# Four-layer network: two attention layers, a state-space layer, an expert layer

A Trainium2 kernel in raw Bass, and a series of changes to it. Each change is traced through the code, then its result is given.

Each engine has a `Lane`, a queue of closures built in Python order; every marked instruction raises the lane's semaphore by one and returns a token, and later instructions wait on such tokens. Each `dma` name has one semaphore that grows by 16 per transfer, and a `Ring` keeps for every buffer the tokens that free it. Layer 2 walks `halves`, 32 entries over `b`, `g` and `c4`, and `merge` interleaves the steps of `main` for one half with `prep` for the next, `conv_x` for the next group and `final` for the half before. `final` adds each group's projected output into `X`. `barrier` makes all lanes wait for the last marks of the four compute lanes before memory is laid out anew.

## The inputs

The reference program's inputs, by name, type and shape:

~~~text
L0_attn_x: float32 [2, 1024, 256]
L0_attn_Wq: float32 [256, 256]
L0_attn_Wk: float32 [256, 256]
L0_attn_Wv: float32 [256, 256]
L0_attn_Wo: float32 [256, 256]
L0_ffn_w_gate_up: float32 [2048, 256]
L0_ffn_w_down: float32 [256, 1024]
L1_attn_Wq: float32 [2048, 256]
L1_attn_Wk: float32 [512, 256]
L1_attn_Wv: float32 [512, 256]
L1_attn_Wo: float32 [256, 2048]
L1_attn_Wkc: float32 [32, 128]
L1_attn_Wgslc: float32 [16, 256]
L1_attn_Wgswa: float32 [16, 256]
L1_ffn_w_gate: float32 [1024, 256]
L1_ffn_w_up: float32 [1024, 256]
L1_ffn_w_down: float32 [256, 1024]
L2_attn_W_in: float32 [256, 4640]
L2_attn_b_in: float32 [4640]
L2_attn_conv_w: float32 [2560, 4]
L2_attn_conv_b: float32 [2560]
L2_attn_A_log: float32 [32]
L2_attn_D_param: float32 [32]
L2_attn_dt_bias: float32 [32]
L2_attn_norm_w: float32 [2048]
L2_attn_W_out: float32 [2048, 256]
L2_attn_b_out: float32 [256]
L2_attn_mup_vector: float32 [4640]
L2_ffn_w1: float32 [704, 256]
L2_ffn_w2: float32 [704, 256]
L2_ffn_w3: float32 [256, 704]
L3_attn_Ws: float32 [256, 32]
L3_attn_Wa: float32 [256, 32]
L3_attn_Wo: float32 [256, 256]
L3_attn_bo: float32 [256]
L3_ffn_router_w: float32 [256, 16]
L3_ffn_W1: float32 [16, 256, 512]
L3_ffn_W2: float32 [16, 512, 256]
~~~

## The kernel

This version passes the check below. Parts that the changes do not touch are left out, as marked.

~~~python
import numpy as np
from contextlib import ExitStack
import concourse.bass as bass
from concourse import mybir
F32 = mybir.dt.float32
U32 = mybir.dt.uint32
I32 = mybir.dt.int32
F32R = mybir.dt.float32r
ALU = mybir.AluOpType
ACT = mybir.ActivationFunctionType
AX = mybir.AxisListType
T = 2048
NT = 16
D = 256
NEG = -1.0e30
X0, XNT0, CONST0, WA0, WF0, WK0, EX0, END = 0, 4096, 8192, 9216, 22224, 28672, 52000, 53200
EW0 = END - 14 * 2048
R0 = END - 24832
SLOTS = (2 * T + 16 * 127) // 128
class Lane:
    def __init__(self, name, sem):
        self.name, self.sem, self.count, self.seen, self.queue = name, sem, 0, {}, []
    def wait(self, tokens):
        for sem, value in tokens:
            if value > self.seen.get(id(sem), 0):
                self.seen[id(sem)] = value
                self.queue.append(lambda e, s=sem, v=value: e.wait_ge(s, v))
    def __call__(self, f, *tokens, mark=True):
        self.wait(flat(tokens))
        if not mark:
            self.queue.append(f)
            return None
        self.count += 1
        self.queue.append(lambda e, s=self.sem: f(e).then_inc(s, 1))
        return (self.sem, self.count)
    def last(self):
        return (self.sem, self.count)
def flat(tokens):
    for t in tokens:
        if t is None:
            continue
        if isinstance(t, list):
            yield from flat(t)
        else:
            yield t
class Ring:
    def __init__(self, bufs):
        self.bufs, self.free, self.at = bufs, [[] for _ in bufs], -1
    def take(self):
        self.at = (self.at + 1) % len(self.bufs)
        return self.at, self.bufs[self.at], self.free[self.at]
    def done(self, i, *tokens):
        self.free[i] = list(flat(tokens))
class Banks:
    def __init__(self, view, n):
        self.view, self.n, self.free, self.at = view, n, [[] for _ in range(n)], 0
    def take(self, two=True):
        w = 2 if two else 1
        self.at += self.at % w
        i = self.at % self.n
        self.at = i + w
        at = slice(i, i + w)
        return at, self.view[:, i * 512:(i + w) * 512], [self.free[j] for j in range(i, i + w)]
    def done(self, at, *tokens):
        for j in range(at.start, at.stop):
            self.free[j] = list(flat(tokens))
class Net:
    def __init__(self, nc, ctx, ins, outs):
        self.nc, self.ins, self.outs = nc, ins, outs
        with nc.sbuf_tensor("whole", [128, END], F32) as self.whole:
            pass
        self.front = ctx.enter_context(nc.sbuf_tensor("front", [128, R0], F32))
        with nc.sbuf_tensor("back", [128, END - R0], F32) as self.back:
            pass
        self.rounded = ctx.enter_context(nc.sbuf_tensor("rounded", [128, END - R0], F32R))
        self.PS = ctx.enter_context(nc.psum_tensor("ps", [128, 8, 512], F32))
        mk = lambda n: ctx.enter_context(nc.semaphore(n))
        self.pe = Lane("pe", mk("s_pe"))
        self.act = Lane("act", mk("s_act"))
        self.dve = Lane("dve", mk("s_dve"))
        self.pool = Lane("pool", mk("s_pool"))
        self.sp = Lane("sp", mk("s_sp"))
        self.mk = mk
        self.dsem = {}
        self.later = []
        self.xg = nc.dram_tensor("xg", (SLOTS * 128, 256), F32, kind="Internal").ap()
        self.yg = nc.dram_tensor("yg", (SLOTS * 128, 256), F32, kind="Internal").ap()
    def sbr(self, at, *shape):
        return self.view(self.rounded, at - R0, shape)
    def sbw(self, at, *shape):
        return self.view(self.whole, at, shape)
    def sb(self, at, *shape):
        if at >= R0:
            return self.view(self.back, at - R0, shape)
        return self.view(self.front, at, shape)
    def view(self, tensor, at, shape):
        n = int(np.prod(shape))
        assert 0 <= at and at + n <= tensor.shape[1]
        v = tensor[:, at:at + n]
        if len(shape) == 2:
            v = v.rearrange("p (a b) -> p a b", a=shape[0])
        elif len(shape) == 3:
            v = v.rearrange("p (a b c) -> p a b c", a=shape[0], b=shape[1])
        return v
    def dma(self, name, out, in_, *tokens, lane=None):
        if name not in self.dsem:
            self.dsem[name] = [self.mk("d_" + name), 0]
        s = self.dsem[name]
        s[1] += 16
        (lane or self.sp)(lambda e, sem=s[0]: e.dma_start(out, in_).then_inc(sem, 16), *tokens, mark=False)
        return (s[0], s[1])
    def barrier(self):
        lanes = [self.pe, self.act, self.dve, self.pool]
        marks = [l.last() for l in lanes]
        for l in lanes + [self.sp]:
            l.wait(marks)
# ... lines 117 to 136 left out
    def norm(self, X, XNT, XN=None, work=WK0):
# ... lines 138 to 143 left out
        for i in range(NT):
            t = dve(lambda e, i=i: e.bn_stats(st[:, i, :], X[:, i, :]))
            t = dve(lambda e, i=i: e.bn_aggr(mv[:, i, :], st[:, i, :]), t)
        t = act(lambda e: e.activation(sd, mv[:, :, 1], ACT.Sqrt, bias=self.eps), t)
        trs = dve(lambda e: e.reciprocal(sd, sd), t)
        tl = []
        tm = self.dve.last()
        for i0 in range(0, NT, 4):
            pend = []
            (b0, p0, f0), (b1, p1, f1) = ps.take(), ps.take()
            for i in range(i0, i0 + 4):
# ... lines 155 to 158 left out
                t = dve(lambda e, i=i, xn=xn: e.tensor_scalar(xn, X[:, i, :], mv[:, i, 0:1], sd[:, i:i + 1],
                                                              ALU.subtract, ALU.mult), trs, tm, fr)
                for c, (p, f) in enumerate(((p0, f0), (p1, f1))):
                    t2 = pe(lambda e, p=p, xn=xn, c=c, j=i - i0: e.transpose(
                        p[:, j * 128:j * 128 + 128], xn[:, c * 128:c * 128 + 128], self.ident), t, f)
# ... lines 164 to 171 left out
    def flush(self):
        for f in self.later:
            f()
        self.later = []
    def proj(self, ps, lhsT, rhs, n, nk, *tokens):
        for k in range(nk):
            t = self.pe(lambda e, k=k, a=lhsT(k), b=rhs(k): e.matmul(ps, a, b, start=(k == 0), stop=(k == nk - 1)),
                        *tokens, mark=(k == nk - 1))
        return t
    def project_add(self, X, first, n, ring, lhsT, rhs, nk, *tokens):
        for i in range(0, n, 2):
            pi, p, pf = ring.take()
            for j in range(2):
                t = self.proj(p[:, j * 256:j * 256 + 256], lambda k: lhsT(i + j, k), rhs, 256, nk, pf, *tokens)
            x = X[:, first + i:first + i + 2, :]
            t2 = self.dve(lambda e, p=p, x=x: e.tensor_tensor(x, x, p.rearrange("p (a b) -> p a b", a=2), ALU.add), t)
            ring.done(pi, t2)
        return t
    def ffn(self, X, XNT, nf, wg, wu, wd, rows, gate, work, tw, out_scale=None):
# ... lines 191 to 195 left out
        H = Ring([self.sb(work + 1536 + 512 * nf * i, nf, 512) for i in range(2)])
# ... lines 197 to 214 left out
        def down(tt, hi, h, th):
            t = self.project_add(X, tt * 4, 4, d_r, lambda i, k: h[:rows(k), k, i * 128:i * 128 + 128],
                                 lambda k: wd(k)[:rows(k), :], nf, th, tw)
            H.done(hi, t)
# ... lines 219 to 225 left out
    def attend(self, units, nh, work, score, scale, pscale, pv, rings, npt=4, after=None):
        pe, act, dve, pool = self.pe, self.act, self.dve, self.pool
        s_r, t_r = rings
        PB = [self.sb(work + nh * 1024 * i, nh, 1024) for i in range(2)]
# ... lines 230 to 233 left out
        def scores(n, u, h):
# ... lines 235 to 250 left out
            P = PB[n % 2]
# ... lines 252 to 256 left out
            def finish(t=t):
                t = dve(lambda e: e.reciprocal(st[:, 2, h:h + 1], st[:, 1, h:h + 1]), t)
                r = 2
                if g is not None:
                    t = dve(lambda e: e.tensor_tensor(st[:, 3, h:h + 1], g, st[:, 2, h:h + 1], ALU.mult), t)
                    r = 3
                return (dve if h == nh - 1 else pool)(lambda e: e.tensor_scalar(
                    P[:, h, :nk], P[:, h, :nk], st[:, r, h:h + 1], 1.0, ALU.mult, ALU.mult), t)
            g = pscale(u, h)
            return finish
        def blocks(n, u, tp):
            qt = u[-1]
            P = PB[n % 2]
# ... lines 270 to 286 left out
            def mul(j):
                pi, PT, t2 = pts[j]
                t = pv(u, j, PT, t2)
                PTr.done(pi, t)
# ... lines 291 to 320 left out
    def layer0(self, X, XNT):
        pe, act, dve, pool = self.pe, self.act, self.dve, self.pool
        I = self.ins
# ... lines 324 to 336 left out
        Q = self.sb(WK0, 4, 1024)
        Kt = self.sb(WK0 + 4096, 1024)
        V = self.sb(WK0 + 5120, 8, 16, 32)
# ... lines 340 to 347 left out
        def make_qk(b, ht):
            free = state.get("qfree")
            done = []
            for tt in range(2):
                tok = slice(b * 1024 + tt * 512, b * 1024 + tt * 512 + 512)
                o = slice(tt * 512, tt * 512 + 512)
                W = slice(ht * 128, ht * 128 + 128)
# ... lines 355 to 372 left out
        def make_v(b):
            for i in range(8):
                oi, o, of = t_r.take()
                tok = slice(b * 1024 + i * 128, b * 1024 + i * 128 + 128)
                t = self.proj(o[:, 0:256], lambda k: XNT[:, k, tok], lambda k: Wv[:, k, :], 256, 2, of, tw)
                t = act(lambda e, o=o, i=i: e.activation(V[:, i, :, 0:16],
                        o[:, 0:256].rearrange("p (h d) -> p h d", h=16), ACT.Copy), t, state.get("vfree"))
                t_r.done(oi, t)
            state["v"] = t
        cur = {}
        def score(u, h):
            b, ht, qt = u
            if (b, ht) not in state:
                make_qk(b, ht)
            return Q[:, h, qt * 128:qt * 128 + 128], lambda c0, c1: Kt[:, c0:c1], state[(b, ht)]
        def after_score(u, h, t):
            if u[-1] == 7 and h == 3:
                state["qfree"] = t
# ... lines 391 to 408 left out
        def out_proj(b):
            t = self.project_add(X, b * 8, 8, t_r, lambda i, k: aT[:, k, i * 128:i * 128 + 128],
                                 lambda k: Wo[:, k, :], 4, state["a"])
            state["afree"] = t
            if b == 0:
                make_v(1)
# ... lines 415 to 422 left out
    def layer1(self, X, XNT):
        pe, act, dve, pool = self.pe, self.act, self.dve, self.pool
        I = self.ins
# ... lines 426 to 440 left out
        Q = self.sb(WK0, 4, 1024)
        Kt = self.sb(WK0 + 4096, 1024)
        V = self.sb(WK0 + 5120, 8, 512)
        aT = self.sb(WK0 + 9216, 4, 1024)
        G = self.sb(WK0 + 13312, 16, 16)
# ... lines 446 to 485 left out
        def make_v(b):
            for i in range(8):
                oi, o, of = t_r.take()
                tok = slice(b * 1024 + i * 128, b * 1024 + i * 128 + 128)
                t = self.proj(o, lambda k: XNT[:, k, tok], lambda k: Wv[:, k, :], 512, 2, of, tw)
                t = act(lambda e, o=o, i=i: e.activation(V[:, i, :], o, ACT.Copy), t, state.get("vfree"))
                t_r.done(oi, t)
            state["v"] = t
        def score(u, h):
            b, g, qt = u
            if (b, g) not in state:
                make_qk(b, g)
            return Q[:, h, qt * 128:qt * 128 + 128], lambda c0, c1: Kt[:, c0:c1], state[(b, g)]
        def after_score(u, h, t):
            if u[-1] == 7 and h == 3:
                state["qfree"] = t
# ... lines 502 to 519 left out
        def out_proj(b, g):
            t = self.project_add(X, b * 8, 8, t_r, lambda i, k: aT[:, k, i * 128:i * 128 + 128],
                                 lambda k: Wo[:, g * 4 + k, :], 4, state["a"])
            state["afree"] = t
            if (b, g) == (0, 3):
                make_v(1)
# ... lines 526 to 534 left out
    def layer2(self, X, XNT):
        pe, act, dve, pool = self.pe, self.act, self.dve, self.pool
        I = self.ins
# ... lines 538 to 551 left out
        for dst, src in ((Win, "l2_win"), (Wout, "l2_wout"), (vec, "l2_vec"), (dv, "l2_dt"), (bout, "l2_bout")):
            tw = self.dma("w_a", dst, I[src])
        self.norm(X, XNT)
        for i in range(4):
            pool(lambda e, i=i: e.tensor_copy(ident4[:, i * 128:i * 128 + 128], self.ident))
        for i in range(NT):
            tx = pool(lambda e, i=i: e.tensor_tensor(X[:, i, :], X[:, i, :], bout, ALU.add), tw, dve.last())
        tbm = dve(lambda e: e.tensor_tensor(bm, bin_, mup, ALU.mult), tw)
        self.barrier()
        BC = self.sb(WK0, 4, 1024)
        BT = self.sb(WK0 + 4096, 8, 256)
        RAW = self.sb(WK0 + 6144, 2, 1032)
# ... lines 564 to 568 left out
        XD = self.sb(WK0 + 10256, 8, 256)
        LT = self.sb(WK0 + 12304, 4, 8, 128)
        Y = self.sb(WK0 + 16400, 2, 1024)
        CP = self.sb(WK0 + 18448, 1024)
        R = self.sb(WK0 + 19472, 2048)
# ... lines 574 to 585 left out
        W = [self.sb(WK0 + 512 * i, 16, 32) for i in range(6)]
# ... lines 587 to 624 left out
        for h in Hb.bufs:
            pool(lambda e, h=h: e.memset(h, 0.0))
        tpad = pool(lambda e: e.memset(RAW[:, :, 0:3], 0.0))
        self.barrier()
        def raw(col, tile, slot, b, *free):
            for tt in range(2):
                tok = slice(b * 1024 + tt * 512, b * 1024 + tt * 512 + 512)
                ai, p, af = aR.take()
                t = self.proj(p, lambda k: Win[:, k, col:col + 128], lambda k: XNT[:, k, tok], 512, 2, af)
                t = act(lambda e, p=p, tt=tt: e.activation(RAW[:, slot, 3 + tt * 512:3 + tt * 512 + 512], p,
                        ACT.Identity, scale=mup[:, tile:tile + 1], bias=bm[:, tile:tile + 1]), t, *free)
                aR.done(ai, t)
            return t
        def conv(slot, ct, dst, t, *free):
            t = pool(lambda e: e.tensor_scalar(dst, RAW[:, slot, 0:1024], cw[:, ct * 4:ct * 4 + 1], 1.0, ALU.mult,
                                               ALU.mult), t, *free)
            for k in range(1, 4):
                t = dve(lambda e, k=k: e.scalar_tensor_tensor(dst, RAW[:, slot, k:k + 1024],
                        cw[:, ct * 4 + k:ct * 4 + k + 1], dst, ALU.mult, ALU.add), t)
            return t, act(lambda e: e.activation(dst, dst, ACT.Silu, bias=cb[:, ct:ct + 1]), t)
        def merge(*lists):
            steps = [((i + 0.5) / len(l), n, f) for n, l in enumerate(lists) for i, f in enumerate(l)]
            for _, _, f in sorted(steps, key=lambda s: (s[0], s[1])):
                f()
        rfree = [None, None]
        last, S_ = {}, {}
        sg_t = {}
        def conv_bc(b):
            tbc = []
            for n in range(4):
                s = n % 2
                t = raw(4096 + n * 128, 32 + n, s, b, rfree[s])
                rfree[s], t = conv(s, 16 + n, BC[:, n, :], t, last.get("bc"))
                tbc.append(t)
            for c in range(8):
                bi, bp, bf = bR.take()
                for n in range(2):
                    t = pe(lambda e, n=n, bp=bp, c=c: e.transpose(bp[:, n * 128:n * 128 + 128],
                           BC[:, n, c * 128:c * 128 + 128], self.ident), tbc[n], bf)
                tbt = act(lambda e, bp=bp, c=c: e.activation(BT[:, c, :], bp[:, 0:256], ACT.Copy), t, last.get("bc"))
                bR.done(bi, tbt)
            S_["bc"], S_["bt"] = tbc, tbt
        def conv_x(b, g):
            XC = XCs[g % 2]
            out = []
            S_["xc", b, g] = tcx = []
            def one(s):
                tile = 2 * g + s
                t = raw(2048 + tile * 128, 16 + tile, s, b, rfree[s])
                S_["raw", s] = t
            def first(s):
                ct = 2 * g + s
                S_["cv", s] = pool(lambda e: e.tensor_scalar(XC[:, s, :], RAW[:, s, 0:1024], cw[:, ct * 4:ct * 4 + 1],
                                                             1.0, ALU.mult, ALU.mult), S_["raw", s],
                                   last.get(("xc", g % 2)))
            def tap(s, k):
                ct = 2 * g + s
                S_["cv", s] = dve(lambda e: e.scalar_tensor_tensor(XC[:, s, :], RAW[:, s, k:k + 1024],
                                  cw[:, ct * 4 + k:ct * 4 + k + 1], XC[:, s, :], ALU.mult, ALU.add), S_["cv", s])
                if k == 3:
                    rfree[s] = S_["cv", s]
                    tcx.append(act(lambda e: e.activation(XC[:, s, :], XC[:, s, :], ACT.Silu, bias=cb[:, ct:ct + 1]),
                                   S_["cv", s]))
            return [lambda: one(0), lambda: one(1), lambda: first(0), lambda: first(1)] + [
                lambda s=s, k=k: tap(s, k) for s in range(2) for k in (1, 2, 3)]
        def prep(b, g, c4):
            XC, tcx = XCs[g % 2], S_["xc", b, g]
            gg, ct = g % 4, 2 + g // 4
            o = slice(b * 1024 + c4 * 512, b * 1024 + c4 * 512 + 512)
            w5 = slice(c4 * 512, c4 * 512 + 512)
            out = []
            def load():
                q = slice(32 * gg, 32 * gg + 32)
                for r in range(4):
                    S_["crep"] = self.dma("crep%d" % c4, Crep[32 * r:32 * r + 32, w5], BC[q, ct, w5], S_["bc"],
                                          last.get(("crep", c4)))
                if c4 == 0:
                    gi, sg, gf = sel.take()
                    S_["sg"] = (gi, sg, pool(lambda e: e.tensor_copy(sg.rearrange("p (a b) -> p a b", a=4),
                        self.ident[:, 32 + 4 * g:36 + 4 * g].unsqueeze(2).broadcast_to([128, 4, 32])), gf))
            def scan(h):
                bi, bp, bf = bR.take()
                hh = 4 * g + h
                t = pe(lambda e: e.matmul(bp, self.ident[:, hh:hh + 1].broadcast_to([128, 128]), R[:, o], start=True,
                                          stop=True), bf)
                tl = dve(lambda e: e.tensor_tensor_scan(LT[:, h, c4 * 4:c4 * 4 + 4, :].rearrange("p a b -> p (a b)"),
                         bp, ident4, 0.0, ALU.mult, ALU.add), t, last.get(("main", c4)))
                bR.done(bi, tl)
                S_["tl", c4] = tl
            def cp():
                gi, sg, tsg = S_["sg"]
                tc = S_["crep"]
                bi, bp, bf = bR.take()
                t = pe(lambda e: e.matmul(bp, sg, R[:, o], start=True, stop=True), tsg, bf)
                sel.done(gi, t)
                dve(lambda e: e.tensor_copy(ach[:, c4 * 4:c4 * 4 + 4], bp[:, 127:512:128]), t, last.get(("main", c4)))
                tcp = dve(lambda e: e.tensor_tensor(CP[:, w5], Crep[:, w5], bp, ALU.mult), t, tc,
                          last.get(("main", c4)))
                bR.done(bi, tcp)
                last["crep", c4] = tcp
                S_["tcp", c4] = tcp
            def xd(c):
                bi, bp, bf = bR.take()
                for s in range(2):
                    t = pe(lambda e, s=s: e.transpose(bp[:, s * 128:s * 128 + 128], XC[:, s, c * 128:c * 128 + 128],
                                                      self.ident), tcx[s], bf)
                t = dve(lambda e: e.tensor_tensor(
                    XD[:, c, :].rearrange("p (h d) -> p h d", h=4), bp[:, 0:256].rearrange("p (h d) -> p h d", h=4),
                    dt[:, b * 8 + c, 4 * g:4 * g + 4].unsqueeze(2).broadcast_to([128, 4, 64]), ALU.mult), t,
                    last.get(("main", c4)))
                bR.done(bi, t)
                S_["txd", c] = t
            out = [load]
            for k in range(4):
                out += [lambda k=k: scan(k), lambda k=k: xd(4 * c4 + k)]
            return out + [cp]
        def main(b, g, c4):
            XC = XCs[g % 2]
            bt, ct = g // 4, 2 + g // 4
            q = slice(32 * (g % 4), 32 * (g % 4) + 32)
            L = {}
            def begin():
                L["y"] = [yR.take(), yR.take()]
                if c4 == 0:
                    S_["h"] = None
            def one(c):
                o = slice(c * 128, c * 128 + 128)
                di, bd, df = Bd.take()
                tl, tbt = S_["tl", c4], S_["bt"]
                tbd = dve(lambda e: e.tensor_tensor(bd, BT[:, c, 32 * g:32 * g + 32].unsqueeze(1).broadcast_to(
                    [128, 4, 32]), LT[:, :, c, 127:128].broadcast_to([128, 4, 32]), ALU.mult), tl, tbt, df)
                bi, bp, bf = bR.take()
                t = pe(lambda e: e.matmul(bp[:, 0:128], BC[q, bt, o], BC[q, ct, o], start=True, stop=True), bf,
                       S_["bc"])
                tm = dve(lambda e: e.tensor_tensor(LT[:, :, c, :], LT[:, :, c, :],
                         bp[:, 0:128].unsqueeze(1).broadcast_to([128, 4, 128]), ALU.mult), t, tbd)
                bR.done(bi, tm)
                L["tm", c] = tm
                if c < 7:
                    si, sp_, sf = sR.take()
                    for h in range(4):
                        tS = pe(lambda e, h=h: e.matmul(sp_[32 * h:32 * h + 32, :], bd[:, h, :],
                                XD[:, c, h * 64:h * 64 + 64], start=True, stop=True), tbd, S_["txd", c], sf,
                                mark=(h == 3))
                    Bd.done(di, tS)
                    L["s", c] = (si, sp_, tS)
                else:
                    Bd.done(di, tbd)
            def two(c):
                o = slice(c * 128, c * 128 + 128)
                w = slice((c % 4) * 128, (c % 4) * 128 + 128)
                hcur, tm, tcp = S_["h"], L["tm", c], S_["tcp", c4]
                for s in range(2):
                    y, yf = L["y"][s][1], L["y"][s][2]
                    if c > 0:
                        pe(lambda e, s=s, y=y: e.matmul(y[:, w], hcur[0][:, s * 128:s * 128 + 128], CP[:, o],
                           start=True, stop=True, skip_group_check=True), hcur[1], tcp, yf, mark=False)
                    for k in range(2):
                        h = 2 * s + k
                        t = pe(lambda e, h=h, k=k, y=y: e.matmul(y[64 * k:64 * k + 64, w],
                               XD[:, c, h * 64:h * 64 + 64], LT[:, h, c, :], start=(c == 0), stop=True,
                               skip_group_check=True), tm, S_["txd", c], yf, mark=(h == 3))
                if hcur:
                    Hb.done(hcur[2], t)
                if c < 7:
                    si, sp_, tS = L["s", c]
                    hi, hn, hf = Hb.take()
                    for h in range(4):
                        qq, cc = slice(32 * h, 32 * h + 32), slice(64 * h, 64 * h + 64)
                        if c == 0:
                            th = dve(lambda e, qq=qq, cc=cc: e.tensor_copy(hn[qq, cc], sp_[qq, :]), tS, hf)
                        else:
                            th = dve(lambda e, qq=qq, cc=cc: e.scalar_tensor_tensor(hn[qq, cc], hcur[0][qq, cc],
                                     ach[qq, c:c + 1], sp_[qq, :], ALU.mult, ALU.add), tS, hf, hcur[1])
                    sR.done(si, th)
                    S_["h"] = (hn, th, hi)
                L["t"] = last["main", c4] = t
            def gate(s):
                tile = 2 * g + s
                tok = slice(b * 1024 + c4 * 512, b * 1024 + c4 * 512 + 512)
                ai, p, af = aR.take()
                tz = self.proj(p, lambda k: Win[:, k, tile * 128:tile * 128 + 128], lambda k: XNT[:, k, tok], 512, 2,
                               af)
                zi, z, zf = Zr.take()
                tz = act(lambda e: e.activation(z, p, ACT.Silu, scale=mup[:, tile:tile + 1], bias=bm[:, tile:tile + 1]),
                         tz, zf)
                aR.done(ai, tz)
                L["z", s] = (zi, z, tz)
            def end(s):
# ... lines 814 to 816 left out
                yi, y, _ = L["y"][s]
                t1 = dve(lambda e: e.scalar_tensor_tensor(Y[:, s, w5], XC[:, s, w5], Dv[:, tile:tile + 1], y, ALU.mult,
                                                          ALU.add), L["t"], last.get(("y", c4)))
                yR.done(yi, t1)
                t2 = dve(lambda e: e.tensor_tensor(Y[:, s, w5], Y[:, s, w5], z, ALU.mult), t1, tz)
                Zr.done(zi, t2)
                S_["fin", c4, s] = t2
                last["xc", g % 2] = t1
                if (b, g, c4, s) == (1, 6, 1, 1):
                    self.dma("w_f", W12, I["l2_w12"], t1)
            k = 4 * c4
            return [begin, lambda: one(k), lambda: gate(0), lambda: one(k + 1), lambda: two(k), lambda: gate(1),
                    lambda: one(k + 2), lambda: two(k + 1), lambda: one(k + 3), lambda: two(k + 2), lambda: two(k + 3),
                    lambda: end(0), lambda: end(1)]
        def final(b, g, c4):
            w5 = slice(c4 * 512, c4 * 512 + 512)
            L = {}
            def square(s):
                qi, sq, qf = sqR.take()
                L["q", s] = (qi, sq, act(lambda e: e.activation(sq, Y[:, s, w5], ACT.Square), S_["fin", c4, s], qf))
            def var():
                ai, p, af = aR.take()
                for i in range(4):
                    for s in range(2):
                        qi, sq, tq = L["q", s]
                        t = pe(lambda e, i=i, s=s, sq=sq: e.matmul(p[:, 2 * i:2 * i + 2],
                               sq[:, i * 128:i * 128 + 128], self.ones[:, 0:2], start=(s == 0), stop=(s == 1)), tq, af)
                for s in range(2):
                    sqR.done(L["q", s][0], t)
                ri, r, rf = rsR.take()
                t = dve(lambda e: e.tensor_scalar(r, p[:, 0:8], 1.0 / 256.0, 1e-5, ALU.mult, ALU.add), t, rf)
                aR.done(ai, t)
                t = pool(lambda e: e.tensor_tensor(r, r, self.mhalf, ALU.pow), t)
                L["r"] = (ri, r, t)
            def out(i):
                ri, r, tr = L["r"]
                ai, p, af = aR.take()
                ty = [S_["fin", c4, 0], S_["fin", c4, 1]]
                for j in range(2):
                    c = c4 * 512 + (i + j) * 128
                    t = self.proj(p[:, j * 256:j * 256 + 256], lambda k: Y[:, k, c:c + 128],
                                  lambda k: Wout[:, 2 * g + k, :], 256, 2, af, ty)
                for j in range(2):
                    x = X[:, b * 8 + c4 * 4 + i + j, :]
                    t2 = dve(lambda e, x=x, j=j: e.scalar_tensor_tensor(x, p[:, j * 256:j * 256 + 256],
                             r[:, 2 * (i + j):2 * (i + j) + 1], x, ALU.mult, ALU.add), t, tr)
                aR.done(ai, t2)
                last["y", c4] = t
                if i == 2:
                    rsR.done(ri, t2)
            return [lambda: square(0), lambda: square(1), var, lambda: out(0), lambda: out(2)]
        halves = [(b, g, c4) for b in range(2) for g in range(8) for c4 in range(2)]
        for n, (b, g, c4) in enumerate(halves):
            if (g, c4) == (0, 0):
                last["bc"] = [last.get(k) for k in (("main", 1), ("crep", 0), ("crep", 1))]
                conv_bc(b)
                if b == 0:
                    merge(conv_x(b, g))
                merge(prep(b, g, 0))
            nxt = halves[n + 1] if n + 1 < len(halves) else None
            lists = [main(b, g, c4)]
            if nxt and nxt != (1, 0, 0):
                lists.append(prep(*nxt))
            if c4 == 0 and n + 2 < len(halves):
                lists.append(conv_x(*halves[n + 2][:2]))
            if n:
                lists.append(final(*halves[n - 1]))
            merge(*lists)
        merge(final(*halves[-1]))
        self.barrier()
        XH, XL = self.sbr(R0, 2, 2048), self.sbr(R0 + 4096, 2, 2048)
        Q12 = self.sbr(R0 + 8192, 2, 1408)
        Q3 = self.sbr(R0 + 11008, 6, 256)
        st = self.sb(WA0, 8)
        tmp = self.sb(WA0 + 512, 1408)
        ps = Ring([self.PS[:, i, :] for i in (0, 1)])
        tf = self.dma("w_f", W3, I["l2_w3"])
        for tt in range(4):
            for k in range(2):
                tok = slice(tt * 512, tt * 512 + 512)
                t = act(lambda e, k=k, tok=tok: e.activation(XH[:, k, tok], XNT[:, k, tok], ACT.Copy))
                pool(lambda e, k=k, tok=tok: e.tensor_tensor(XL[:, k, tok], XNT[:, k, tok], XH[:, k, tok],
                                                             ALU.subtract), t)
        dve.wait([tf])
        for n, (w, q) in enumerate(((W12[:, :, 0:704], Q12[:, :, 0:704]), (W12[:, :, 704:1408], Q12[:, :, 704:1408]),
                                    (W3, Q3))):
            t = dve(lambda e, n=n, w=w: e.tensor_reduce(st[:, n:n + 1], w, AX.XY, ALU.add, apply_absolute_value=True))
# ... lines 904 to 918 left out
    def ffn_ternary(self, X, XP, nf, Q12, Q3, rows, work):
# ... lines 920 to 925 left out
        H = Ring([self.sbr(R0 + 12544 + 1024 * nf * i, 2, nf, 512) for i in range(2)])
        half = Q12.shape[2] // 2
        def up(tt):
            hi, h, hf = H.take()
# ... lines 930 to 952 left out
        def down(tt, hi, h, th):
            t = self.project_add(X, tt * 4, 4, d_r, lambda i, k: h[:rows(k // 2), k % 2, k // 2, i * 128:i * 128 + 128],
                                 lambda k: Q3[:rows(k // 2), k // 2, :], 2 * nf, th)
            H.done(hi, t)
# ... lines 957 to 963 left out
    def layer3(self, X, XNT):
        pe, act, dve, pool = self.pe, self.act, self.dve, self.pool
        I = self.ins
# ... lines 967 to 971 left out
        XN = self.sb(P0 + 1024, 16, 256)
        QT, KT = self.sb(P0 + 5120, 1024), self.sb(P0 + 6144, 1024)
        AW = P0 + 7168
        MW = AW + 3584
        PR = self.sb(MW + 4352, 16, 2)
# ... lines 977 to 979 left out
        for dst, src in ((Wsa, "l3_wsa"), (Wo, "l3_wo"), (bo, "l3_bo"), (Wr, "l3_wr")):
            tw = self.dma("w_a", dst, I[src])
        te = []
        def load(e, *tokens):
            at = EW0 + 2048 * e if e < 14 else XNT0 + 2048 * (e - 14)
            self.dma("exp", self.sbw(at, 2, 512), I["l3_w1"][:, e], *tokens)
            te[:] = [self.dma("exp", self.sbw(at + 1024, 4, 256), I["l3_w2"][:, e], *tokens)]
# ... lines 987 to 1001 left out
        IF = self.sb(MW + 2064, 16, 2)
# ... lines 1003 to 1087 left out
        YT = self.sb(R0, 2, 16, 256)
        cur = {}
        tg = {}
        def combine(i):
            t = None
            for n in range(2):
                t = dve(lambda e, n=n: e.scalar_tensor_tensor(X[:, i, :], YT[:, n, i, :], PR[:, i, n:n + 1],
                                                              X[:, i, :], ALU.mult, ALU.add), tg[i // 4], t, tp)
        def score(u, h):
            b, qt = u
            r = slice(32 * b, 32 * b + 32)
            return QT[r, qt * 128:qt * 128 + 128], lambda c0, c1: KT[r, c0:c1], tq
# ... lines 1100 to 1136 left out
    def indirect(self, name, out, oo, in_, io, *tokens):
        if name not in self.dsem:
            self.dsem[name] = [self.mk("d_" + name), 0]
        s = self.dsem[name]
        s[1] += 16
        self.pool(lambda e, sem=s[0]: e.indirect_dma_start(out, oo, in_, io).then_inc(sem, 16), *tokens, mark=False)
        return (s[0], s[1])
    def clear(self):
        zero = self.sb(CONST0 + 784, 128)
        t = self.pool(lambda e: e.memset(zero, 0.0))
        n = SLOTS * 2
        return self.dma("clear", self.xg.rearrange("(p a) (b c) -> p (a b) c", p=128, c=128),
                        zero.unsqueeze(1).broadcast_to([128, n, 128]), t)
    def experts(self, at, tcol, tw, tsc):
        pe, act, dve = self.pe, self.act, self.dve
        G = Ring([self.sb(at + 256 * i, 256) for i in range(3)])
        XT = Ring([self.sbw(at + 768 + 256 * i, 256) for i in range(3)])
        H = Ring([self.sb(at + 1536 + 512 * i, 512) for i in range(2)])
        HT = Ring([self.sbw(at + 2560 + 512 * i, 512) for i in range(2)])
        Y = Ring([self.sb(at + 3584 + 256 * i, 256) for i in range(3)])
        x_r, g_r, h_r, y_r = (Ring([self.PS[:, i, :] for i in (j, j + 1)]) for j in (0, 2, 4, 6))
        tiles = [{} for _ in range(SLOTS)]
        col = {}
        out = [None] * 3
        def fetch(s):
            d = tiles[s]
            d["gi"], d["g"], free = G.take()
            d["tg"] = self.dma(f"xg{d['gi']}", d["g"], self.xg[s * 128:s * 128 + 128, :], tsc, free)
        def turn_x(s):
            d = tiles[s]
            pi, p, pf = x_r.take()
            for k in range(2):
                t = pe(lambda e, k=k: e.transpose(p[:, k * 128:k * 128 + 128], d["g"][:, k * 128:k * 128 + 128],
                                                  self.ident), d["tg"], pf, mark=(k == 1))
            G.done(d["gi"], t)
            d["xi"], d["xt"], free = XT.take()
            d["tx"] = dve(lambda e: e.tensor_copy(d["xt"], p[:, 0:256]), t, free)
            x_r.done(pi, d["tx"])
            if s + 3 < SLOTS:
                fetch(s + 3)
        def pick(e, s):
            col[s] = e.value_load(tcol[0:1, s:s + 1].bitcast(I32), min_val=XNT0, max_val=EW0 + 13 * 2048)
        def up(s):
            d = tiles[s]
            pi, p, pf = g_r.take()
            pe(lambda e: pick(e, s), tw, mark=False)
            for k in range(2):
                t = pe(lambda e, k=k: e.matmul(p, d["xt"][:, k * 128:k * 128 + 128],
                                               self.whole[:, bass.ds(col[s] + k * 512, 512)], start=(k == 0),
                                               stop=(k == 1)), d["tx"], pf, mark=(k == 1))
            XT.done(d["xi"], t)
            d["hi"], d["h"], free = H.take()
            d["th"] = act(lambda e: e.activation(d["h"], p, ACT.Silu), t, free)
            g_r.done(pi, d["th"])
        def turn_h(s):
            d = tiles[s]
            pi, p, pf = h_r.take()
            for k in range(4):
                t = pe(lambda e, k=k: e.transpose(p[:, k * 128:k * 128 + 128], d["h"][:, k * 128:k * 128 + 128],
                                                  self.ident), d["th"], pf, mark=(k == 3))
            H.done(d["hi"], t)
            d["ti"], d["ht"], free = HT.take()
            d["tt"] = dve(lambda e: e.tensor_copy(d["ht"], p), t, free)
            h_r.done(pi, d["tt"])
        def down(s):
            d = tiles[s]
            pi, p, pf = y_r.take()
            for k in range(4):
                t = pe(lambda e, k=k: e.matmul(p[:, 0:256], d["ht"][:, k * 128:k * 128 + 128],
                                               self.whole[:, bass.ds(col[s] + 1024 + k * 256, 256)], start=(k == 0),
                                               stop=(k == 3)), d["tt"], pf, mark=(k == 3))
            HT.done(d["ti"], t)
            yi, y, free = Y.take()
            t = act(lambda e: e.activation(y, p[:, 0:256], ACT.Copy), t, free)
            y_r.done(pi, t)
            out[yi] = self.dma(f"yg{yi}", self.yg[s * 128:s * 128 + 128, :], y, t)
            Y.done(yi, out[yi])
        for s in range(3):
            fetch(s)
        for n in range(-2, SLOTS + 1):
            if n + 2 < SLOTS:
                turn_x(n + 2)
            if 0 <= n + 1 < SLOTS:
                up(n + 1)
            if 0 <= n < SLOTS:
                turn_h(n)
            if n >= 1:
                down(n - 1)
        return out
def build(nc, ins, outs, first=0, layers=4):
    with ExitStack() as ctx:
        k = Net(nc, ctx, ins, outs)
        block = ctx.enter_context(nc.Block())
        X = k.sb(X0, 16, 256)
        XNT = k.sb(XNT0, 2, 2048)
        tx = k.dma("x", X, ins["x"])
        k.consts()
        k.dve.wait([tx])
        for n in range(first, layers):
            if n == max(first, 1):
                k.tclear = k.clear()
            (k.layer0, k.layer1, k.layer2, k.layer3)[n](X, XNT)
        k.barrier()
        to = k.dma("out", outs["out"], X)
        k.sp.wait([to])
        @block.sync
        def _(e):
            for f in k.sp.queue:
                f(e)
        @block.tensor
        def _(e):
            for f in k.pe.queue:
                f(e)
        @block.scalar
        def _(e):
            for f in k.act.queue:
                f(e)
        @block.vector
        def _(e):
            for f in k.dve.queue:
                f(e)
        @block.gpsimd
        def _(e):
            for f in k.pool.queue:
                f(e)
def kmajor(w):
    k, n = w.shape
    return np.ascontiguousarray(w.reshape(k // 128, 128, n).transpose(1, 0, 2))
def rope(n, d):
    inv = (np.float32(1.0) / np.power(np.float32(10000.0), np.arange(d // 2, dtype=np.float32) / np.float32(d // 2)))
    ang = np.arange(n, dtype=np.float32)[:, None] * inv.astype(np.float32)[None, :]
    return np.cos(ang).T.astype(np.float32), np.sin(ang).T.astype(np.float32)
def layout(i):
# ... lines 1270 to 1285 left out
    a["l0_tq"] = np.tile(np.concatenate([c, c, -s, s]) * q, (4, 1))
    a["l0_tc"] = np.tile(np.concatenate([c, c, c, c]), (4, 1))
    a["l0_ts"] = np.tile(np.concatenate([-s, s, -s, s]), (4, 1))
# ... lines 1289 to 1301 left out
    a["l2_wout"] = kmajor(i["L2_attn_W_out"])
    col = lambda v, n: v.reshape(n, 128).T
    cw = i["L2_attn_conv_w"].reshape(20, 128, 4).transpose(1, 0, 2).reshape(128, 80)
    a["l2_vec"] = np.concatenate([col(i["L2_attn_mup_vector"][:4608], 36), col(i["L2_attn_b_in"][:4608], 36), cw,
                                  col(i["L2_attn_conv_b"], 20), col(np.repeat(i["L2_attn_D_param"], 64), 16),
                                  col(i["L2_attn_norm_w"], 16)], axis=1)
    a["l2_dt"] = np.broadcast_to(np.stack([i["L2_attn_b_in"][4608:], i["L2_attn_mup_vector"][4608:],
                                           i["L2_attn_dt_bias"], i["L2_attn_A_log"]])[None], (128, 4, 32))
    a["l2_bout"] = np.broadcast_to(i["L2_attn_b_out"][None], (128, 256))
    a["l2_w12"] = kmajor(np.concatenate([i["L2_ffn_w1"].T, i["L2_ffn_w2"].T], axis=1))
    w3 = np.zeros((768, 256), np.float32)
    w3[:704] = i["L2_ffn_w3"].T
# ... lines 1314 to 1321 left out
def kernel(**inputs):
    import concourse.bacc as bacc
    from concourse.bass_utils import run_bass_kernel_spmd as run
    arrays = layout({k: np.asarray(v) for k, v in inputs.items()})
    arrays = {k: np.ascontiguousarray(v) for k, v in arrays.items()}
    nc = bacc.Bacc("TRN2", target_bir_lowering=False, num_devices=1)
    ins = {k: nc.dram_tensor(k, v.shape, mybir.dt.from_np(v.dtype), kind="ExternalInput").ap()
           for k, v in arrays.items()}
    outs = {"out": nc.dram_tensor("out", (128, 16, 256), F32, kind="ExternalOutput").ap()}
    build(nc, ins, outs)
    r = run(nc, [arrays], core_ids=[0]).results[0]["out"]
    return np.ascontiguousarray(r.reshape(128, 16, 256).transpose(1, 0, 2)).reshape(2, 1024, 256)
~~~

## The check

Each version is built for the chip and then run in the instruction-level simulator with its race detector on. The run must end, and the outputs must be finite and agree with the reference within bounds. A version can fail by a data race (a PSUM bank conflict among them), a semaphore race, a deadlock, NaN or inf, wrong values, a read of memory that it has not written, or a refusal by the build. The simulator fills memory that was never written with NaN and refuses most reads of bytes that still belong to an earlier tile.

## Change 1, to the kernel above

~~~diff
--- before.py
+++ after.py
@@ -64,15 +64,15 @@
     def done(self, at, *tokens):
         for j in range(at.start, at.stop):
             self.free[j] = list(flat(tokens))
-class Net:
+class K:
     def __init__(self, nc, ctx, ins, outs):
         self.nc, self.ins, self.outs = nc, ins, outs
-        with nc.sbuf_tensor("whole", [128, END], F32) as self.whole:
+        with nc.sbuf_tensor("whole", [128, END], F32) as self.W:
             pass
-        self.front = ctx.enter_context(nc.sbuf_tensor("front", [128, R0], F32))
-        with nc.sbuf_tensor("back", [128, END - R0], F32) as self.back:
+        self.F = ctx.enter_context(nc.sbuf_tensor("front", [128, R0], F32))
+        with nc.sbuf_tensor("back", [128, END - R0], F32) as self.B:
             pass
-        self.rounded = ctx.enter_context(nc.sbuf_tensor("rounded", [128, END - R0], F32R))
+        self.R = ctx.enter_context(nc.sbuf_tensor("rounded", [128, END - R0], F32R))
         self.PS = ctx.enter_context(nc.psum_tensor("ps", [128, 8, 512], F32))
         mk = lambda n: ctx.enter_context(nc.semaphore(n))
         self.pe = Lane("pe", mk("s_pe"))
@@ -86,13 +86,13 @@
         self.xg = nc.dram_tensor("xg", (SLOTS * 128, 256), F32, kind="Internal").ap()
         self.yg = nc.dram_tensor("yg", (SLOTS * 128, 256), F32, kind="Internal").ap()
     def sbr(self, at, *shape):
-        return self.view(self.rounded, at - R0, shape)
+        return self.view(self.R, at - R0, shape)
     def sbw(self, at, *shape):
-        return self.view(self.whole, at, shape)
+        return self.view(self.W, at, shape)
     def sb(self, at, *shape):
         if at >= R0:
-            return self.view(self.back, at - R0, shape)
-        return self.view(self.front, at, shape)
+            return self.view(self.B, at - R0, shape)
+        return self.view(self.F, at, shape)
     def view(self, tensor, at, shape):
         n = int(np.prod(shape))
         assert 0 <= at and at + n <= tensor.shape[1]
@@ -883,6 +883,7 @@
                 lists.append(final(*halves[n - 1]))
             merge(*lists)
         merge(final(*halves[-1]))
+        self.dma("w_f", W12, I["l2_w12"], pe.last())
         self.barrier()
         XH, XL = self.sbr(R0, 2, 2048), self.sbr(R0 + 4096, 2, 2048)
         Q12 = self.sbr(R0 + 8192, 2, 1408)
@@ -1182,7 +1183,7 @@
             pe(lambda e: pick(e, s), tw, mark=False)
             for k in range(2):
                 t = pe(lambda e, k=k: e.matmul(p, d["xt"][:, k * 128:k * 128 + 128],
-                                               self.whole[:, bass.ds(col[s] + k * 512, 512)], start=(k == 0),
+                                               self.W[:, bass.ds(col[s] + k * 512, 512)], start=(k == 0),
                                                stop=(k == 1)), d["tx"], pf, mark=(k == 1))
             XT.done(d["xi"], t)
             d["hi"], d["h"], free = H.take()
@@ -1203,7 +1204,7 @@
             pi, p, pf = y_r.take()
             for k in range(4):
                 t = pe(lambda e, k=k: e.matmul(p[:, 0:256], d["ht"][:, k * 128:k * 128 + 128],
-                                               self.whole[:, bass.ds(col[s] + 1024 + k * 256, 256)], start=(k == 0),
+                                               self.W[:, bass.ds(col[s] + 1024 + k * 256, 256)], start=(k == 0),
                                                stop=(k == 3)), d["tt"], pf, mark=(k == 3))
             HT.done(d["ti"], t)
             yi, y, free = Y.take()
@@ -1225,7 +1226,7 @@
         return out
 def build(nc, ins, outs, first=0, layers=4):
     with ExitStack() as ctx:
-        k = Net(nc, ctx, ins, outs)
+        k = K(nc, ctx, ins, outs)
         block = ctx.enter_context(nc.Block())
         X = k.sb(X0, 16, 256)
         XNT = k.sb(XNT0, 2, 2048)
~~~

The class `Net` and its whole, front, back and rounded tensors get shorter names, and `W12` is loaded from `l2_w12` once more after the last `final`, behind `pe.last()`. Two things are to be checked: whether the second `w_f` transfer into `W12` is ordered after the first one and after every other access to those bytes, and whether every use of the renamed attributes resolves to the intended tensor.

The first transfer is issued in `end` under `if (b, g, c4, s) == (1, 6, 1, 1):`, behind `t1`. Afterwards `prep(1, 7, 1)` puts four `crep1` transfers on the same `sp` queue. `W12` spans 128 partitions and each `crep1` piece 32, so each runs on all 16 engines. The page "DMA: Bandwidth & Descriptors" of the Trainium skill says that an engine's increment lands only after that engine's earlier writes. `cp` waits for the full `crep1` count, `two` waits for `tcp`, and the last matmul of `final` follows on `pe`, so `pe.last()` implies that the first transfer has landed. The kernel above keeps `W12` intact from there to `tensor_reduce`, so no other tile uses those bytes in between. The reads stand behind `dve.wait([tf])`, whose value is now 16 higher and counts both `W12` transfers and the `W3` one.

`self.W`, `self.F`, `self.B` and `self.R` hold the tensors "whole", "front", "back" and "rounded", allocated in the same order and shapes. `sbw`, `sb`, `sbr` and both expert matmuls use the matching name. The `W` and `R` inside `layer2` are locals, so no attribute is replaced.

Verdict: it passes the check.

Result: the version passed the check.

## Change 2, to the kernel above

~~~diff
--- before.py
+++ after.py
@@ -643,7 +643,7 @@
                         cw[:, ct * 4 + k:ct * 4 + k + 1], dst, ALU.mult, ALU.add), t)
             return t, act(lambda e: e.activation(dst, dst, ACT.Silu, bias=cb[:, ct:ct + 1]), t)
         def merge(*lists):
-            steps = [((i + 0.5) / len(l), n, f) for n, l in enumerate(lists) for i, f in enumerate(l)]
+            steps = [((i + 0.5) / len(l) * w, n, f) for n, (l, w) in enumerate(lists) for i, f in enumerate(l)]
             for _, _, f in sorted(steps, key=lambda s: (s[0], s[1])):
                 f()
         rfree = [None, None]
@@ -871,18 +871,18 @@
                 last["bc"] = [last.get(k) for k in (("main", 1), ("crep", 0), ("crep", 1))]
                 conv_bc(b)
                 if b == 0:
-                    merge(conv_x(b, g))
-                merge(prep(b, g, 0))
+                    merge((conv_x(b, g), 1))
+                merge((prep(b, g, 0), 1))
             nxt = halves[n + 1] if n + 1 < len(halves) else None
-            lists = [main(b, g, c4)]
+            lists = [(main(b, g, c4), 1)]
             if nxt and nxt != (1, 0, 0):
-                lists.append(prep(*nxt))
+                lists.append((prep(*nxt), 1))
             if c4 == 0 and n + 2 < len(halves):
-                lists.append(conv_x(*halves[n + 2][:2]))
+                lists.append((conv_x(*halves[n + 2][:2]), 0.7))
             if n:
-                lists.append(final(*halves[n - 1]))
-            merge(*lists)
-        merge(final(*halves[-1]))
+                lists.append((final(*halves[n - 1]), 1))
+            merge(*lists[::-1])
+        merge((final(*halves[-1]), 1))
         self.barrier()
         XH, XL = self.sbr(R0, 2, 2048), self.sbr(R0 + 4096, 2, 2048)
         Q12 = self.sbr(R0 + 8192, 2, 1408)
~~~

`merge` now takes pairs of a step list and a weight, `conv_x` gets weight 0.7, and the lists of each half are passed in reverse order. Two things are to be checked: whether each step still finds the tokens it reads from `last`, `S_` and `rfree` already set by the right producer, and whether each `take` on the shared rings `aR` and `bR` still follows the `done` that frees its buffer.

The key `(i + 0.5) / len(l) * w` grows with `i`, so each list keeps its own order and only steps of different lists change places. `halves` alternates `c4`. While `main` works on one `c4`, `prep` sets `tl`, `tcp` and `txd` for the other, and `final` reads `S_["fin", c4, s]` of the other, set one merge before. `conv_x` runs at `c4 == 0` for the next group. It writes the `XCs` of the other parity, whose `last` token an earlier merge set, and its `tcx` is first indexed one half later at the earliest. `rfree[s]` passes from one `conv_x` or `conv_bc` to the next. Every token is therefore set before the merge or earlier in the same list.

`aR` is taken in `raw`, `gate`, `var` and `out`, and `bR` in `conv_bc`, `scan`, `xd`, `cp` and the `one` of `main`. Each calls `take` and the matching `done` before it returns, so the next taker finds the last holder's token in any order. `yR`, `sR`, `Zr`, `sqR` and `rsR` each belong to one list. All waits name increments queued earlier, so no circle forms.

Verdict: it passes the check.

Result: the version passed the check.

## Change 3, to the kernel above

~~~diff
--- before.py
+++ after.py
@@ -672,21 +672,10 @@
                 tile = 2 * g + s
                 t = raw(2048 + tile * 128, 16 + tile, s, b, rfree[s])
                 S_["raw", s] = t
-            def first(s):
-                ct = 2 * g + s
-                S_["cv", s] = pool(lambda e: e.tensor_scalar(XC[:, s, :], RAW[:, s, 0:1024], cw[:, ct * 4:ct * 4 + 1],
-                                                             1.0, ALU.mult, ALU.mult), S_["raw", s],
-                                   last.get(("xc", g % 2)))
-            def tap(s, k):
-                ct = 2 * g + s
-                S_["cv", s] = dve(lambda e: e.scalar_tensor_tensor(XC[:, s, :], RAW[:, s, k:k + 1024],
-                                  cw[:, ct * 4 + k:ct * 4 + k + 1], XC[:, s, :], ALU.mult, ALU.add), S_["cv", s])
-                if k == 3:
-                    rfree[s] = S_["cv", s]
-                    tcx.append(act(lambda e: e.activation(XC[:, s, :], XC[:, s, :], ACT.Silu, bias=cb[:, ct:ct + 1]),
-                                   S_["cv", s]))
-            return [lambda: one(0), lambda: one(1), lambda: first(0), lambda: first(1)] + [
-                lambda s=s, k=k: tap(s, k) for s in range(2) for k in (1, 2, 3)]
+            def two(s):
+                rfree[s], t = conv(s, 2 * g + s, XC[:, s, :], S_["raw", s], last.get(("xc", g % 2)))
+                tcx.append(t)
+            return [lambda: one(0), lambda: one(1), lambda: two(0), lambda: two(1)]
         def prep(b, g, c4):
             XC, tcx = XCs[g % 2], S_["xc", b, g]
             gg, ct = g % 4, 2 + g // 4
~~~

In `conv_x`, the separate `first` and `tap` steps are replaced by one step `two` per slot, which calls `conv`, so the list has four steps. Two things are to be checked: whether `rfree[s]` and `last.get(("xc", g % 2))` still guard the reuse of `RAW` and `XC`, and whether `tcx` holds both `Silu` tokens, in slot order, before any `xd` step indexes it.

`conv` issues one pool instruction behind `t` and `*free`, then three DVE taps in a chain, then `Silu`; it returns the third tap's token and the `Silu` token. `two(s)` hands it `S_["raw", s]`, the same `ct` and `last.get(("xc", g % 2))`. Tap 1 waits for the pool instruction, so the third tap's token, kept in `rfree[s]`, covers all four reads of that `RAW` slot, and `raw` makes the next ACT write wait for it. `XCs[g % 2]` was last used by the group two places back, whose `end(1)` set `last["xc", g % 2]` in an earlier merge, behind `L["t"]` and so behind the PE transposes. The `main` beside `conv_x` reads the other parity.

`tcx` starts empty, and `merge` keeps the order `two(0)`, `two(1)`, with keys 0.625 and 0.875. `prep(b, g, 0)` runs one half after `conv_x(b, g)`; for group (0, 0) a separate `merge(conv_x(b, g))` stands in front of it, and for (1, 0) it follows `conv_bc(1)`. Both entries exist, in slot order, when `xd` reads `tcx[s]`.

Verdict: it passes the check.

Result: the version passed the check.
